# A change to a kernel

A Trainium2 kernel in Tile. Each change is traced through the code before it is run; then its result is given, and at the end why.

## The inputs

From the reference program:

~~~python
kernel_name = 'mk_conv_attn_hybrid_d2_conv_nchw256_c1d509'
~~~

The reference program's inputs, by name, type and shape:

~~~text
x: float32 [8, 256, 32, 32]
L0_conv_wq: float32 [4, 64, 64]
L0_conv_wk: float32 [4, 64, 64]
L0_conv_wv: float32 [4, 64, 64]
L0_conv_w_off_dw: float32 [64, 1, 6, 6]
L0_conv_b_off_dw: float32 [64]
L0_conv_w_off_pw: float32 [2, 64]
L0_conv_cpb_w1: float32 [64, 2]
L0_conv_cpb_b1: float32 [64]
L0_conv_cpb_w2: float32 [64, 64]
L0_conv_cpb_b2: float32 [64]
L0_conv_cpb_w3: float32 [1, 64]
L0_conv_cpb_b3: float32 [1]
L0_conv_w_out: float32 [256, 256]
L0_conv_b_out: float32 [256]
L1_attn_q_weight: float32 [256, 256]
L1_ffn_router_w: float32 [8, 256]
L1_ffn_w1: float32 [8, 256, 256]
L1_ffn_b1: float32 [8, 256]
L1_ffn_w2: float32 [8, 256, 256]
L1_ffn_b2: float32 [8, 256]
~~~

## The kernel

This version passes the check below. Parts that the changes do not touch are left out, as marked.

~~~python
from contextlib import ExitStack
import numpy as np
import concourse.bass as bass
import concourse.tile as tile
from concourse import mybir
from concourse._compat import with_exitstack
F32 = mybir.dt.float32
I32 = mybir.dt.int32
AF = mybir.ActivationFunctionType
ALU = mybir.AluOpType
AX = mybir.AxisListType
PSUM = bass.MemoryType.PSUM
P = 128
C = 256
H = W = 32
N = H * W
NJ = 64
KS = 6
E = 8
Q = 256
EPS = 1e-5
LARGE, SMALL = 256, 128
def tiles_of(slots):
    return (2 * N + E * (slots - 1)) // slots
TILES = tiles_of(SMALL) + 1
ROWS = max(tiles_of(LARGE) * LARGE, TILES * SMALL)
_PAR = [
# ... lines 28 to 31 left out
_CST = [
    ("ident", 128), ("gavg", 128), ("base", 128), ("basef", 128),
    ("gq", 1), ("cx", 1), ("cy", 8), ("rev", 8),
    ("one", 1), ("before", 128), ("full", 8), ("upto", E * E), ("tiles", TILES), ("form", 12),
]
def _columns(spec):
    at, out = 0, {}
    for name, n in spec:
        out[name] = slice(at, at + n)
        at += n
    return out, at
PAR, NPAR = _columns(_PAR)
CST, NCST = _columns(_CST)
STEPS = 128
TURNS = STEPS // 2
def second_form(b, table, n):
    return n % 2 == 1
def in_order(tc, free):
    last, loose = {}, {}
    def after(ins, before):
        tc.add_manual_dep(
            ins, before.name,
            mybir.DependencyInfo(mybir.DependencyClass.NoSync, mybir.DependencyReason.DATA),
            reason="in order",
        )
    for ins in tc.nc.cur_bb.bb.instructions:
        before, others = last.get(ins.engine), loose.setdefault(ins.engine, [])
        if before is not None and (ins.name in free or not others):
            after(ins, before)
        if ins.name in free:
            others.append(ins)
        else:
            for other in others:
                after(ins, other)
            others.clear()
            last[ins.engine] = ins
@with_exitstack
def tile_conv_attn_hybrid(ctx: ExitStack, tc: tile.TileContext, x, par, qw, w1, w2_, cst, out):
    nc = tc.nc
    NB = x.shape[0]
    cpool = ctx.enter_context(tc.tile_pool(name="const", bufs=1))
    one = ctx.enter_context(tc.tile_pool(name="one", bufs=1))
    small = ctx.enter_context(tc.tile_pool(name="small", bufs=2))
    t8 = ctx.enter_context(tc.tile_pool(name="t8", bufs=7))
    t2 = ctx.enter_context(tc.tile_pool(name="t2", bufs=11))
    hpool = ctx.enter_context(tc.tile_pool(name="h", bufs=1))
    w1pool = ctx.enter_context(tc.tile_pool(name="w1", bufs=2))
    w2pool = ctx.enter_context(tc.tile_pool(name="w2", bufs=2))
    abpool = ctx.enter_context(tc.tile_pool(name="ab", bufs=2))
    dram = ctx.enter_context(tc.tile_pool(name="dram", bufs=3, space=bass.MemoryType.DRAM))
    ps_s = ctx.enter_context(tc.tile_pool(name="ps_s", bufs=1, space=PSUM))
    ps_h = ctx.enter_context(tc.tile_pool(name="ps_h", bufs=2, space=PSUM))
    ps_a = ctx.enter_context(tc.tile_pool(name="ps_a", bufs=1, space=PSUM))
    ps_m = ctx.enter_context(tc.tile_pool(name="ps_m", bufs=2, space=PSUM))
    def big(name):
        return t8.tile([P, 2, N], F32, tag="t8", name=name)
    def low(name, shape=(P, 2, Q)):
        return t2.tile(list(shape), F32, tag="t2", name=name)
    def psum(name):
        return ps_m.tile([P, 512], F32, tag="ps", name=name)
    def tokens(name):
        return big(name).rearrange("p a (m d) -> p (a m) d", d=C)
    def acc(name):
        return ps_a.tile([P, 512], F32, tag="acc", name=name)
    attending = sorting = False
    def aside(name):
        return psum(name) if attending else acc(name)
    def xin(b):
        return x[b].rearrange("(k p) h w -> p k (h w)", p=P)
    xb0 = big("xb")
    nc.sync.dma_start(out=xb0, in_=xin(0))
    cs = cpool.tile([P, NCST], F32, name="cs")
    nc.scalar.dma_start(out=cs, in_=cst)
    pr_ = cpool.tile([P, NPAR], F32, name="pr_")
    nc.scalar.dma_start(out=pr_, in_=par)
    qwt = cpool.tile([P, 2, C], F32, name="qwt")
    nc.sync.dma_start(out=qwt, in_=qw.rearrange("(k p) e -> p k e", p=P))
    def par_(name):
        return pr_[:, PAR[name]]
    def cst_(name):
        return cs[:, CST[name]]
# ... lines 113 to 121 left out
    pwf = cpool.tile([P, 4, 32], F32, name="pwf")
    nc.vector.tensor_copy(pwf, pw.unsqueeze(2).to_broadcast([P, 4, 32]))
    frames = [cpool.tile([P, 36, 2, W + 2], F32, name=f"qp{n}") for n in range(2)]
    for qp in frames:
        nc.gpsimd.memset(qp, 0.0)
    c3s = [cpool.tile([P, 2, 2, 16], F32, name=f"c3{n}") for n in range(2)]
    for c3 in c3s:
        nc.gpsimd.memset(c3, 0.0)
    kvd = cpool.tile([P, 2, P], F32, name="kvd")
    nc.gpsimd.memset(kvd, 0.0)
    ncb2 = cpool.tile([P, 1], F32, name="ncb2")
    nc.vector.tensor_scalar(ncb2, par_("cb2"), -1.0, None, ALU.mult)
    lin_ = cpool.tile([P, 2], F32, name="lin_")
    lp = psum("lin")
# ... lines 136 to 138 left out
    lp = psum("lin")
# ... lines 140 to 142 left out
    lin = cpool.tile([P, 2, 12], F32, name="lin")
    nc.vector.tensor_scalar(lin[:, 0], cst_("form"), lp[:, 0:1], None, ALU.mult)
    nc.vector.tensor_scalar(lin[:, 1], cst_("form"), lp[:, 1:2], par_("cb3"), ALU.mult, ALU.add)
    def inside(qp, k, h):
        return qp.rearrange("p (f r) k x -> p r f k x", f=4)[:, 4 * h : 4 * h + 4, :, k, 1 : W + 1]
    def halves(h):
        return slice(h * 512, (h + 1) * 512)
    def quarter(q):
        return slice(q * Q, (q + 1) * Q)
    def run(steps):
        for _ in steps:
            pass
    xss = [nc.dram_tensor(f"xs{n}", [ROWS, C], F32, kind="Internal").ap() for n in range(2)]
    power = cpool.tile([P, 8], F32, name="power")
# ... lines 157 to 160 left out
    run0, run1, run2 = (cpool.tile([P, 14, E], F32, name=f"run{n}") for n in range(3))
# ... lines 162 to 164 left out
    ends = cpool.tile([P, 9], F32, name="ends")
    nc.vector.memset(ends, 0.0)
    def prep(b, xb, st):
        qp = frames[b % 2]
        stats = small.tile([P, 2, 2, 6], F32, name="stats")
        mv = small.tile([P, 2, 2], F32, name="mv")
        for k in range(2):
            for h in range(2):
                nc.vector.bn_stats(stats[:, k, h, :], xb[:, k, halves(h)])
            nc.vector.bn_aggr(mv[:, k, :], stats[:, k, :, :].rearrange("p h s -> p (h s)"))
            yield
        gm = aside("gm")
        nc.tensor.matmul(gm[:, 0:2], lhsT=cst_("gavg"), rhs=mv[:, :, 0], start=True, stop=True)
        gmean = small.tile([P, 2], F32, name="gmean")
        nc.vector.tensor_copy(gmean, gm[:, 0:2])
        dm = small.tile([P, 2], F32, name="dm")
        nc.vector.tensor_sub(dm, mv[:, :, 0], gmean)
        nc.vector.tensor_mul(dm, dm, dm)
        nc.vector.tensor_add(dm, dm, mv[:, :, 1])
        yield
        gv = aside("gv")
        nc.tensor.matmul(gv[:, 0:2], lhsT=cst_("gavg"), rhs=dm, start=True, stop=True)
        grs = small.tile([P, 2], F32, name="grs")
        nc.vector.tensor_scalar(grs, gv[:, 0:2], EPS, None, ALU.add)
        yield
        nc.gpsimd.tensor_tensor(grs, grs, power[:, 0:2], ALU.pow)
        yield
        xn = xb
        for k in range(2):
            nc.vector.tensor_scalar(
                xn[:, k, :], xb[:, k, :], gmean[:, k : k + 1], grs[:, k : k + 1], ALU.subtract, ALU.mult
            )
            yield
        for k in range(2):
            for h in range(2):
                qs = (aside if h else psum)("qs")
                nc.tensor.matmul(qs, lhsT=wq[:, k, :], rhs=xn[:, k, halves(h)], start=True, stop=True)
                nc.scalar.copy(inside(qp, k, h), qs.rearrange("p (r f x) -> p r f x", f=4, x=W))
            yield
        oc = one.tile([P, 16, 8], F32, name="oc")
        dw = par_("dw")
        for t in range(KS * KS):
            ky, kx = divmod(t, KS)
            row = (26, 0, 9, 18, 27, 1)[ky]
            tap = qp[:, row : row + 8].rearrange("p r k x -> p (r k) x")[:, :, kx : kx + 29 : 4]
            if t == 0:
                nc.vector.tensor_scalar(oc, tap, dw[:, 0:1], par_("dwb"), ALU.mult, ALU.add)
            else:
                nc.vector.scalar_tensor_tensor(oc, tap, dw[:, t : t + 1], oc, ALU.mult, ALU.add)
            if t % 3 == 2:
                yield
        nc.scalar.activation(oc, oc, AF.Gelu)
        oa = oc.rearrange("p (y k) x -> p k y x", k=2)
        yield
        op = aside("op")
        for g in range(2):
            for c in range(2):
                nc.tensor.matmul(
                    op.rearrange("p (c k g y x) -> p c k g y x", c=2, k=2, g=2, x=8)[:, c, :, g, :, :],
                    lhsT=pw[:, 2 * g + c : 2 * g + c + 1].to_broadcast([P, P]), rhs=oa, start=True, stop=True,
                )
        opf = psum("opf")
        nc.tensor.matmul(
            opf[:, 0:128].rearrange("p (k y x) -> p k y x", k=2, x=8),
            lhsT=pwf.rearrange("p a x -> p (a x)"), rhs=oa, start=True, stop=True,
        )
        gk = one.tile([P, 640], F32, name="gk")
# ... lines 232 to 234 left out
        for c in range(2):
            gc = gk[:, c * 256 : (c + 1) * 256].rearrange("p (n j) -> p n j", j=NJ)
            nc.vector.scalar_tensor_tensor(
                gc, gc, 4.0, base[:, c * NJ : (c + 1) * NJ].unsqueeze(1).to_broadcast([P, 4, NJ]), ALU.mult, ALU.add
            )
        nc.vector.scalar_tensor_tensor(gk[:, 512:640], gk[:, 512:640], 4.0, cst_("basef"), ALU.mult, ALU.add)
        nc.vector.tensor_scalar(gk, gk, 2.0 / 7.0, -1.0, ALU.mult, ALU.add)
        ft = one.tile([P, 2 * NJ], F32, name="ft")
        nc.vector.tensor_scalar(ft, gk[:, 512:640], -1.0, cst_("gq"), ALU.mult, ALU.add)
        yield
        fl = gk[:, 512:640]
        nc.scalar.activation(fl, ft, AF.Abs)
        nc.scalar.activation(fl, fl, AF.Ln, bias=1.0)
        yield
        nc.vector.tensor_scalar(ft, ft, 0.0, 2.0, ALU.is_ge, ALU.mult)
        nc.vector.scalar_tensor_tensor(ft, ft, -1.0, fl, ALU.add, ALU.mult)
        yield
        fp = aside("fp")
        nc.tensor.transpose(fp[:, 0:128], ft, ident)
        fr = ft.rearrange("p (c f) -> p c f", c=2)
        fpv = fp[:, 0:128].rearrange("p (g c x) -> p c g x", g=2, c=2)
        nc.vector.tensor_copy(fr[:, 0].rearrange("p (g x) -> p g x", g=2), fpv[:, 0])
        nc.vector.tensor_copy(
            fr[:, 1].rearrange("p (h g y) -> p h g y", h=2, g=2),
            fpv[:, 1].rearrange("p g (h y) -> p h g y", h=2),
        )
        fd = dram.tile([2, NJ, P], F32, name="fd")
# ... lines 262 to 270 left out
        yield
        nc.vector.tensor_scalar(gk[:, 0:512], gk[:, 0:512], 1.0, 16.0, ALU.add, ALU.mult)
        yield
        hx = gk[:, 0:256]
        nc.scalar.activation(hx, gk[:, 0:256], AF.Abs, bias=cst_("cx"))
        nc.scalar.activation(hx, hx, AF.Relu, bias=1.0, scale=-1.0)
        wt = big("wt")
        wt = wt.rearrange("p a (t f) -> p (a t) f", f=256)
# ... lines 279 to 281 left out
        yield
        for t in range(0, 10, 2):
            if t:
                w2_ = wt[:, t - 2 : t, :]
                nc.gpsimd.tensor_tensor(w2_, w2_, hx.unsqueeze(1).to_broadcast([P, 2, 256]), ALU.mult)
            if t < 8:
                tp = aside("tp")
                tpv = tp.rearrange("p (t k c) -> p t k c", k=2, c=P)
                for u in range(2):
                    for k in range(2):
                        nc.tensor.transpose(tpv[:, u, k, :], xn[:, k, (t + u) * P : (t + u + 1) * P], ident)
                nc.scalar.copy(xt[:, t : t + 2], tpv)
                for u in (t, t + 1):
                    nc.scalar.activation(wt[:, u, :], gk[:, 256:512], AF.Abs, bias=cy[:, u : u + 1])
                w2_ = wt[:, t : t + 2, :]
                nc.scalar.activation(w2_, w2_, AF.Relu, bias=1.0, scale=-1.0)
            yield
        st["sampled"] = True
        kv = aside("kv")
        for k in range(2):
            for t in range(8):
                nc.tensor.matmul(
                    kv[:, k * P : (k + 1) * P], lhsT=xt[:, t, k, :], rhs=wt[:, t, k * P : (k + 1) * P],
                    start=(t == 0), stop=(t == 7),
                )
        if b == 0:
            yield
        for g in range(2):
            d = slice(g * 64, (g + 1) * 64)
            nc.vector.tensor_copy(
                kvd[d].rearrange("p k (q g m) -> p k q g m", q=4, g=2)[:, :, :, g, :],
                kv[d, 0:256].rearrange("p (k j) -> p k j", k=2)[:, :, d].rearrange("p k (m q) -> p k q m", q=4),
            )
        yield
        kp = aside("kp")
        for k in range(2):
            nc.tensor.matmul(kp[:, k * P : (k + 1) * P], lhsT=wk[:, k, :], rhs=kvd[:, k, :], start=True, stop=True)
        for k in range(2):
            nc.tensor.matmul(
                kp[:, (2 + k) * P : (3 + k) * P], lhsT=kvd[:, k, :], rhs=wv[:, k, :], start=True, stop=True
            )
        kd = small.tile([P, 2, P], F32, name="kd")
        nc.vector.tensor_scalar(kd, kp[:, 0:256].rearrange("p (k j) -> p k j", k=2), 0.125, None, ALU.mult)
        vt = small.tile([P, 2, P], F32, name="vt")
        nc.vector.tensor_copy(vt, kp[:, 256:512].rearrange("p (k j) -> p k j", k=2))
        for kh in range(4):
            ch = c3[:, kh // 2, kh % 2]
            f = 4 * min(b, 2) + kh
            nc.vector.tensor_scalar(ch, ch, lin[:, 0, f : f + 1], lin[:, 1, f : f + 1], ALU.mult, ALU.add)
        st.update(kd=kd, vt=vt, qp=qp, c3=c3)
        yield
    def terms(b, k, h, part):
        number = 4 * k + 2 * h + part
        fd = sts[b]["fd"].rearrange("k (s r) f -> k r s f", r=2)
        ta = abpool.tile([P, 16, 2, 32], F32, name="ta")
        nb = abpool.tile([P, 16, 2, 16], F32, name="nb")
        nc_ = abpool.tile([P, 2, 8, 16], F32, name="nc")
        taf = ta.rearrange("p s g x -> p s (g x)")
        nbf = nb.rearrange("p s g y -> p s (g y)")
        ss = slice(part * 16, (part + 1) * 16)
        for r in range(2):
            rs = slice(64 * r, 64 * r + 64)
            nc.sync.dma_start(out=taf[rs], in_=fd[k, r, ss, 0:64].partition_broadcast(64))
            nc.sync.dma_start(out=nbf[rs], in_=fd[k, r, ss, 64 + 32 * h : 96 + 32 * h].partition_broadcast(64))
        def scale():
            nc.scalar.activation(taf, taf, AF.Identity, bias=par_("cb1"), scale=par_("w1x"))
            nc.vector.tensor_scalar(nbf, nbf, par_("w1y"), -1.0, ALU.mult, ALU.mult)
        def second():
            cps = [psum("cp") for _ in range(2)]
            for r, g in ((0, 0), (1, 1), (0, 1), (1, 0)):
                rs, gs = slice(64 * r, 64 * r + 64), slice(64 * g, 64 * g + 64)
                nc.tensor.matmul(
                    cps[r][gs, 0:128], lhsT=par_("w2")[rs, gs], rhs=nb[rs, 1::2, g, :],
                    start=True, stop=True, tile_position=(64 * r, 64 * g),
                )
            for r in range(2):
                nc.scalar.activation(
                    nc_[:, r].rearrange("p s y -> p (s y)"), cps[r][:, 0:128], AF.Identity, bias=ncb2,
                )
        return (ta, nb, nc_, b, number), scale, second
    def first_layer(terms_, n):
        ta, nb, nc_, of, number = terms_
        h1 = hpool.tile([P, 2, 16, W], F32, name="h1", bufs=6)
        a = ta[:, n].unsqueeze(2).to_broadcast([P, 2, 16, W])
        b = nb[:, n].unsqueeze(3).to_broadcast([P, 2, 16, W])
        if second_form(of, number, n):
            nc.vector.tensor_tensor(h1, a, b, ALU.max)
            return h1, nc_[:, :, n // 2]
        nc.gpsimd.tensor_tensor(h1, a, b, ALU.subtract)
        return h1, None
    def rectify(h1, nc_):
        if nc_ is None:
            nc.scalar.activation(h1, h1, AF.Relu)
    def second_layer(h1, nc_):
        h2p = ps_h.tile([P, 2, 512], F32, tag="h2p", name="h2p")
        for r, g in ((0, 0), (1, 1), (0, 1), (1, 0)):
            rs, gs = slice(64 * r, 64 * r + 64), slice(64 * g, 64 * g + 64)
            nc.tensor.matmul(
                h2p[gs, r, :], lhsT=par_("w2")[rs, gs], rhs=h1[rs, g].rearrange("p y x -> p (y x)"),
                start=True, stop=True, tile_position=(64 * r, 64 * g),
            )
        h2 = hpool.tile([P, 2, 512], F32, name="h2", bufs=6)
# ... lines 384 to 391 left out
    def third_layer(st, k, h, part, h2s):
        if part == 0:
            st["sim"] = ps_s.tile([P, 512], F32, tag="sim", name="sim")
# ... lines 395 to 409 left out
        ss = low("ss", (P, 512))
# ... lines 411 to 415 left out
    def softmax(st, k, h, ss, o, bank):
        ex = low("ex", (P, 4, 128))
        def each_head(src, op, name):
            part = small.tile([P, 32], F32, name=name + "p")
            nc.vector.tensor_reduce(part, src.rearrange("p c (j m) -> p (c j) m", m=16), AX.X, op)
            head = small.tile([P, 8], F32, name=name)
            nc.vector.tensor_reduce(
                head.rearrange("p (c g) -> p c g", g=2),
                part.rearrange("p (c q g) -> p c g q", q=4, g=2), AX.X, op,
            )
            return head
        def combine(src, head, op):
            for c in range(4):
                nc.vector.tensor_tensor(
                    ex[:, c].rearrange("p (q g m) -> p q g m", q=4, g=2),
                    src[:, c].rearrange("p (q g m) -> p q g m", q=4, g=2),
                    head[:, 2 * c : 2 * c + 2].unsqueeze(1).unsqueeze(3).to_broadcast([P, 4, 2, 16]), op,
                )
        def turn(src, name):
            tp = bank(name)
            for i in range(4):
                nc.tensor.transpose(tp[:, i * P : (i + 1) * P], src[:, i * P : (i + 1) * P], ident)
            return tp
        lt = turn(ss, "lt").rearrange("p (c j) -> p c j", j=128)
        combine(lt, each_head(lt, ALU.max, "mx"), ALU.subtract)
        yield False
        nc.scalar.activation(ex, ex, AF.Exp)
        yield True
        sm = each_head(ex, ALU.add, "sm")
        nc.vector.reciprocal(sm, sm)
        combine(ex, sm, ALU.mult)
        yield False
        at = low("at", (P, 512))
        nc.scalar.copy(at, turn(ex.rearrange("p c j -> p (c j)"), "at_"))
        yield False
        ov = bank("ov")
        nc.tensor.matmul(ov, lhsT=st["vt"][:, k, :], rhs=at, start=True, stop=True)
        nc.vector.tensor_copy(o[:, k, halves(h)], ov)
        yield False
    def statistics(src, mv):
        s6 = small.tile([P, 6], F32, name="ls6")
        nc.vector.bn_stats(s6, src)
        nc.vector.bn_aggr(mv, s6)
    def factors(mv, n):
        rs = small.tile([P, n], F32, name="lrs")
        nc.vector.tensor_scalar(rs, mv[:, :, 1], EPS, None, ALU.add)
        sh = small.tile([P, n], F32, name="lsh")
        nc.vector.tensor_scalar(sh, mv[:, :, 0], -1.0, None, ALU.mult)
        yield
        nc.gpsimd.tensor_tensor(rs, rs, power[:, 0:n], ALU.pow)
        nc.gpsimd.tensor_tensor(sh, sh, rs, ALU.mult)
        yield
        return rs, sh
    def normalize(src, dst, m0, by):
        rs, sh = by
        for m in range(rs.shape[1]):
            nc.scalar.activation(
                dst[:, m0 + m, :], src[:, m0 + m, :], AF.Identity, bias=sh[:, m : m + 1], scale=rs[:, m : m + 1]
            )
    def attention(b, st, o, rt):
        nonlocal attending
        x = xres.pop(b)
        x1, tt, tn, qt = None, None, None, None
        def residual_bias(h):
            for k in range(2):
                xh = x[:, k, halves(h)]
                nc.scalar.activation(xh, xh, AF.Identity, bias=par_("bo")[:, k : k + 1])
        def to_query(h):
            nonlocal x1, tt, tn, qt
            if h == 0:
                x1 = tokens("x1")
            for pair in (2 * h, 2 * h + 1):
                wp = psum("wp").rearrange("p (u c) -> p u c", u=2)
                for u in range(2):
                    ts = slice((2 * pair + u) * P, (2 * pair + u + 1) * P)
# ... lines 491 to 502 left out
            mv = small.tile([P, 4, 2], F32, name="lmv")
# ... lines 504 to 534 left out
        xu = dram.tile([N, C], F32, name="xu")
        uns = []
        def finish(q):
            mv = small.tile([P, 2, 2], F32, name="lmv2")
            for u in range(2):
                statistics(x1[:, 2 * q + u, :], mv[:, u, :])
            by = yield from factors(mv, 2)
            normalize(x1, ut, 2 * q, by)
            yield
            tp = psum("bp").rearrange("p (k i) -> p k i", k=2)
            for k in range(2):
                for u in range(2):
                    nc.tensor.transpose(
                        tp[:, k, u * P : (u + 1) * P], ut[:, 2 * q + u, k * P : (k + 1) * P], ident
                    )
            un = low("un")
            nc.scalar.copy(un, tp)
            uns.append(un)
            yield
            pair = slice(2 * q, 2 * q + 2)
            nc.gpsimd.tensor_tensor(x1[:, pair, :], x1[:, pair, :], ut[:, pair, :], ALU.add)
            nc.sync.dma_start(out=xu.rearrange("(m p) c -> p m c", p=P)[:, pair, :], in_=x1[:, pair, :])
            if q % 2:
                lq = psum("lq")
                for k in range(2):
                    for p_ in (q - 1, q):
                        nc.tensor.matmul(
                            lq[32 * p_ : 32 * p_ + 32, 0:Q], lhsT=rw[:, k, :], rhs=uns[p_][:, k, :],
                            start=(k == 0), stop=(k == 1), tile_position=(0, 32 * p_),
                        )
                rows = slice(32 * q - 32, 32 * q + 32)
                nc.scalar.copy(lqs[rows], lq[rows, 0:Q])
                yield
        finishing = []
        def others():
            for f in list(finishing):
                if next(f, f) is f:
                    finishing.remove(f)
        def slots(todo, last):
            sg = None
            for n in range(len(todo) + 1):
                sg_, sg = sg, None
                if n < len(todo):
                    q, mp = todo[n]
                    ap = psum("ap").rearrange("p (u i) -> p u i", u=2)
                    for u in range(2):
                        m0 = (2 * mp + u) * P
                        for k in range(2):
                            nc.tensor.matmul(
                                ap[:, u, :], lhsT=tn[:, k, m0 : m0 + P], rhs=qt[:, k, quarter(q)],
                                start=(k == 0), stop=(k == 1),
                            )
                    sg = low("sg")
                    nc.scalar.activation(sg, ap, AF.Sigmoid)
                if sg_ is not None:
                    q, mp = todo[n - 1]
                    first = n == 1 or todo[n - 2][0] != q
                    end = n == len(todo) or todo[n][0] != q
                    if first:
                        vp = acc("vp").rearrange("p (i c) -> p i c", i=2)
                    for u in range(2):
                        for i in range(2):
                            nc.tensor.matmul(
                                vp[:, i, :], lhsT=sg_[:, u, i * P : (i + 1) * P], rhs=tt[:, 2 * mp + u, :],
                                start=(first and u == 0 and i == 0), stop=(end and u == 1), skip_group_check=True,
                            )
                    if end:
                        xs = x1[:, 2 * q : 2 * q + 2, :]
                        nc.vector.tensor_tensor(xs, xs, vp, ALU.add)
                        if last:
                            finishing.append(finish(q))
                yield
        def upper():
            nonlocal attending
            residual_bias(0)
            yield
            yield from to_query(0)
            attending = True
            yield from slots([(q, mp) for q in range(2) for mp in range(2)], False)
            attending = False
        def rest():
            nonlocal attending, sorting, ut, lqs
            for n, _ in enumerate(softmax(st, 1, 1, st["last"], o, psum)):
                if n == 1:
                    residual_bias(1)
# ... lines 620 to 638 left out
            for n in range(16):
# ... lines 640 to 646 left out
                tc.add_to_no_dep_group(group, sent.ins)
                sents.add(sent.ins.name)
                yield
            rt.update(xs=xs, xu=xu)
            mixtures.append((b, experts(b, rt)))
        return upper(), rest()
    def route(lqs, rt, slots_):
        def wide(a):
            return a.unsqueeze(2).to_broadcast([P, 8, E])
        def held(name, shape, dtype=F32):
            return small.tile(list(shape), dtype, name=name)
        revv = rev.unsqueeze(1).to_broadcast([P, 8, E])
        bank = acc("lp")
        def part(n, size=64):
            a = bank[:, Q + 64 * n : Q + 64 * n + size]
            return a.rearrange("p (m e) -> p m e", e=E) if size == 64 else a
        for c in range(2):
            nc.tensor.transpose(bank[:, c * P : (c + 1) * P], lqs[:, c * P : (c + 1) * P], ident)
        lg = part(0)
        nc.vector.tensor_copy(
            lg.rearrange("p (q c) e -> p q c e", c=2),
            bank[:, 0:Q].rearrange("p (c q e) -> p q c e", c=2, q=4)[:, :, :, 0:E],
        )
        def pick(name):
            m = one.tile([P, 8], F32, name="m" + name)
            nc.vector.tensor_reduce(m, lg, AX.X, ALU.max)
            eq, first = part(1), part(2, 8)
            nc.vector.tensor_tensor(eq, lg, wide(m), ALU.is_equal)
            nc.vector.tensor_tensor(eq, eq, revv, ALU.mult)
            nc.vector.tensor_reduce(first, eq, AX.X, ALU.max)
            oh = one.tile([P, 8, E], F32, name="oh" + name)
            nc.vector.tensor_tensor(oh, wide(first), revv, ALU.is_equal)
            return m, oh
        m1, oh1 = pick("1")
        yield
        nc.vector.scalar_tensor_tensor(lg, oh1, -1e30, lg, ALU.mult, ALU.add)
        m2, oh2 = pick("2")
        nc.vector.tensor_tensor(chosen[:, 0:8], oh1, oh2, ALU.add)
        nc.vector.tensor_tensor(m1, m1, m2, ALU.subtract)
        yield
        ws = [held(f"weight{c}", (P, 8)) for c in range(2)]
        nc.scalar.activation(m1, m1, AF.Tanh, scale=0.5)
        sums = one.tile([P, 9, E], F32, name="sums")
        nc.vector.tensor_tensor(run1[:, 4:13], run0[:, 4:13], run0[:, 3:12], ALU.add)
        nc.vector.tensor_tensor(run2[:, 4:13], run1[:, 4:13], run1[:, 2:11], ALU.add)
        nc.vector.tensor_tensor(sums, run2[:, 4:13], run2[:, 0:9], ALU.add)
        yield
        cnt = psum("cnt")[:, 0:72].rearrange("p (m e) -> p m e", e=E)
        nc.tensor.matmul(cnt, lhsT=cst_("before"), rhs=chosen, start=True, stop=False, skip_group_check=True)
        nc.tensor.matmul(cnt, lhsT=cst_("one").to_broadcast([P, P]), rhs=sums, start=False, stop=True, skip_group_check=True)
        most = N // slots_
        need = bank[:, Q + 64 : Q + 64 + 8 * most].rearrange("p (e n) -> p e n", e=E)
        nc.vector.tensor_tensor(
            need, cnt[:, 8, :].unsqueeze(2).to_broadcast([P, E, most]),
            cst_("full")[:, :: slots_ // SMALL].unsqueeze(1).to_broadcast([P, E, most]), ALU.is_gt,
        )
        many = one.tile([P, E], F32, name="many")
        nc.vector.tensor_reduce(many, need, AX.X, ALU.add)
        nc.vector.tensor_tensor(
            part(1), many.unsqueeze(1).to_broadcast([P, E, E]), cst_("upto").rearrange("p (e f) -> p e f", e=E), ALU.mult
        )
        nc.vector.tensor_reduce(ends[:, 1:9], part(1), AX.X, ALU.add)
        for c in range(2):
            nc.vector.tensor_scalar(ws[c], m1, 0.5 - c, 0.5, ALU.mult, ALU.add)
        yield
        at = part(3)
        nc.vector.scalar_tensor_tensor(
            at, ends[:, 0:8].unsqueeze(1).to_broadcast([P, 8, E]), float(slots_), cnt[:, 0:8, :], ALU.mult, ALU.add
        )
        place = one.tile([P, 2, 8], F32, name="place")
        for c, oh in enumerate((oh1, oh2)):
            nc.vector.tensor_tensor(part(1), at, oh, ALU.mult)
            nc.vector.tensor_reduce(place[:, c], part(1), AX.X, ALU.add)
        slot = held("slot", (P, 2, 8), I32)
        nc.vector.tensor_copy(slot, place)
        yield
        which = bank[:, 0 : TILES * (E - 1)].rearrange("p (t e) -> p t e", e=E - 1)
        nc.vector.tensor_tensor(
            which, ends[:, 1:8].unsqueeze(1).to_broadcast([P, TILES, E - 1]),
            cst_("tiles").unsqueeze(2).to_broadcast([P, TILES, E - 1]), ALU.is_le,
        )
        whose = one.tile([P, TILES], F32, name="whose")
        nc.vector.tensor_reduce(whose, which, AX.X, ALU.add)
        expert = held("expert", (P, TILES), I32)
        nc.vector.tensor_copy(expert, whose)
        yield
        rt.update(slot=slot, expert=expert, w=ws)
    def experts(b, rt):
        xs = rt["xs"]
        slots_ = LARGE if b == NB - 1 else SMALL
        several = LARGE // slots_
        rounds = -(-tiles_of(slots_) // several)
        yv = dram.tile([rounds * LARGE, C], F32, name=f"ys{slots_}")
        rows, tokens_, first, second = {}, {}, {}, {}
        def at(t):
            return slice(t * LARGE, (t + 1) * LARGE)
        def fetch(t):
            rows[t] = low("xl")
            nc.sync.dma_start(out=rows[t], in_=xs[at(t), :].rearrange("(s p) c -> p s c", p=P))
        def weights(t, pool, width, w, name):
            f = pool.tile([P, 2, width], F32, name=name)
            for u in range(several):
                n = t * several + u
                e = nc.sync.value_load(rt["expert"][0:1, n : n + 1], min_val=0, max_val=E - 1)
                nc.sync.dma_start(out=f[:, u, :], in_=w[bass.ds(e, 1)].rearrange("e p c -> (e p) c"))
            return f
# ... lines 753 to 755 left out
        first[0] = weights(0, w1pool, 2 * C + 2, w1, "w1")
        yield
        for n in range(rounds + 2):
# ... lines 759 to 774 left out
            if 1 <= n <= rounds:
# ... lines 776 to 786 left out
                for f in range(2):
                    for u in range(several):
                        us = slice(u * slots_, (u + 1) * slots_)
                        nc.scalar.activation(
                            ht[:, f, us], hp[:, f, us], AF.Gelu, bias=f1[:, u, 2 * C + f : 2 * C + f + 1]
                        )
            if n + 1 < rounds:
                first[n + 1] = weights(n + 1, w1pool, 2 * C + 2, w1, "w1")
            if n < rounds:
                xl = rows.pop(n)
                tp = aside("tp").rearrange("p (k i) -> p k i", k=2)
                for k in range(2):
                    for s in range(2):
                        nc.tensor.transpose(tp[:, k, s * P : (s + 1) * P], xl[:, s, k * P : (k + 1) * P], ident)
                tokens_[n] = xg = low("xg")
                nc.scalar.copy(xg, tp)
            if n < rounds + 1:
                yield
        sums.append((b, combine(b, rt, yv)))
    def combine(b, rt, yv):
        xu, slot = rt["xu"], rt["slot"]
        got, xc = {}, {}
        for n in range(22):
            if n >= 8 and n % 4 == 0:
                xl = xc.pop(n // 4 - 2)
                tp = psum("op").rearrange("p (k i) -> p k i", k=2)
                for k in range(2):
                    for u in range(2):
# ... lines 815 to 836 left out
    class Side:
        def __init__(self, prep_steps):
            self.prep, self.waiting, self.busy, self.left = prep_steps, [], True, True
        def step(self):
            busy = False
            if self.waiting and not (sorting and self.busy):
                busy = self.busy
                self.busy = next(self.waiting[0], None)
                if self.busy is None:
                    self.waiting.pop(0)
                    self.busy = True
            if self.left and not busy and not sorting:
                self.left = next(self.prep, self) is not self
        def finish(self):
            while self.left or self.waiting:
                self.step()
    sts, os_, xres = [{} for _ in range(NB)], {}, {}
    first = prep(0, xb0, sts[0])
    while "fd" not in sts[0]:
        next(first)
    total = NB * STEPS
    table, scale, second = terms(0, 0, 0, 0)
    while "sampled" not in sts[0]:
        next(first)
    scale()
    second()
    h1s = [first_layer(table, n) for n in range(4)]
    for h in h1s:
        rectify(*h)
    run(first)
    h2s, side = [], None
    mains, mixtures, sums = [], [], []
    def place(t):
        b, s = divmod(t, STEPS)
        return b, s // 64, s // 32 % 2
    def logits(t):
        b, k, h = place(t)
        ss = third_layer(sts[b], k, h, t // 4 % 8, h2s[:4])
        del h2s[:4]
        if ss is None:
            return None
        if (k, h) == (0, 0):
            os_[b] = big("o")
        if (k, h) == (1, 1):
            sts[b]["last"] = ss
        else:
            return softmax(sts[b], k, h, ss, os_[b], aside)
    def residual(b):
        xres[b] = big("x")
        nc.sync.dma_start(out=xres[b], in_=xin(b))
    def advance(what):
        for steps in list(what):
            if next(steps[1], what) is what:
                what.remove(steps)
    def mix(b, i):
        of = mixtures[0][0] if mixtures else NB
        if of == b - 2 and b < NB - 1:
            due = i in (24, 26) or i > 26 and i % 2 and i not in (35, 37, 39, 59, 61, 63)
        elif of == b - 3:
            due = i == 9
        else:
            due = b == NB - 1 and (i >= TURNS - 2 if of == b - 1 else of < b and i > 9 and (i % 2 or i % 3 == 0))
        if due:
            step(mixtures)
    def step(what):
        if what and next(what[0][1], what) is what:
            what.pop(0)
    for n in range(NB * TURNS):
        b, i = divmod(n, TURNS)
        if i == 0:
            steps = iter(())
            if b + 1 < NB:
                xb = big("xb")
                nc.sync.dma_start(out=xb, in_=xin(b + 1))
                steps = prep(b + 1, xb, sts[b + 1])
            side = Side(steps)
        if b == 0 and i in (8, 16):
            nc.sync.dma_start(
                out=xss[i // 8 - 1].rearrange("(t p) c -> p t c", p=P),
                in_=zero.unsqueeze(1).to_broadcast([P, ROWS // P, C]),
            )
        if i == 46:
            residual(b)
        coming_ = (n // 8 + 1) * 16
        if coming_ < total and n % 8 == 0:
            b_, k_, h_ = place(coming_)
            coming, scale, second = terms(b_, k_, h_, coming_ // 16 % 2)
        if n % 8 == 6 and coming_ < total:
            table = coming
        new = []
        if n + 2 < NB * TURNS:
            new = [first_layer(table, (2 * n + 4 + r) % 16) for r in range(2)]
        h1s += new
        h2s += [second_layer(*h1s.pop(0)) for _ in range(2)]
        for h in new:
            rectify(*h)
        ready = n % 2 == 0 and n and logits(2 * n - 1)
        if coming_ < total:
            if n % 8 == 3:
                scale()
            elif n % 8 == 4:
                second()
        if i > 4:
            side.step()
        if ready:
            side.waiting.append(ready)
        if i == 0 and b:
            mains.append((b, below))
        elif i == 53:
            above, below = attention(b, sts[b], os_.pop(b), {})
            mains.append((b, above))
        advance(mains)
        mix(b, i)
        step(sums)
        if i == TURNS - 1:
            side.finish()
    logits(total - 1)
    mains.append((b, below))
    n = sorted_ = 0
    while mains:
# ... lines 957 to 967 left out
def _blocks(mats):
    a = np.zeros((P, len(mats) // 2, P), np.float32)
    for n, m in enumerate(mats):
        k, g = divmod(n, 2)
        a[g * 64 : (g + 1) * 64, k, g * 64 : (g + 1) * 64] = m
    return a.reshape(P, -1)
def _params(i):
    def twice(a):
        a = np.asarray(a).reshape(64, -1)
        return np.concatenate([a, a], 0)
# ... lines 978 to 1004 left out
def _constants():
# ... lines 1006 to 1008 left out
    cols = {
# ... lines 1010 to 1012 left out
        "basef": np.tile(grid[(p // 32) % 2], (1, 2)),
# ... lines 1014 to 1021 left out
        "tiles": np.broadcast_to(np.arange(TILES)[None, :], (P, TILES)),
# ... lines 1023 to 1030 left out
def arrays_of(inputs):
    i = {k: np.asarray(v) for k, v in inputs.items()}
    def rows(a):
        return a.reshape(E, 2, P, C).transpose(0, 2, 1, 3).reshape(E, P, 2 * C)
    b1 = i["L1_ffn_b1"].reshape(E, 2, P).transpose(0, 2, 1)
    return {
        "in_x": i["x"], "in_par": _params(i), "in_qw": i["L1_attn_q_weight"],
        "in_w1": np.concatenate([rows(i["L1_ffn_w1"]), b1], 2),
        "in_w2": np.concatenate([rows(i["L1_ffn_w2"]), np.broadcast_to(i["L1_ffn_b2"][:, None], (E, P, C))], 2),
        "in_cst": _constants(),
    }
def kernel(**inputs):
# ... lines 1043 to 1046 left out
    args = [
        nc.dram_tensor(name, a.shape, mybir.dt.from_np(a.dtype), kind="ExternalInput").ap()
        for name, a in arrays.items()
    ]
    out = nc.dram_tensor("out_x", arrays["in_x"].shape, F32, kind="ExternalOutput").ap()
# ... lines 1052 to 1056 left out
~~~

## The check

Each version is built for the chip and then run in the instruction-level simulator with its race detector on. The run must end, and the outputs must be finite and agree with the reference within bounds. A version can fail by a data race, a semaphore race, a deadlock, NaN or inf, wrong values, a read of memory that it has not written, or a refusal by the build. The simulator fills memory that was never written with NaN and refuses most reads of bytes that still belong to an earlier tile. Tile gives a tile its slot at its first write; tiles of one tag take their slots in the order in which the code first writes them, while other ready work may be reordered; a deadlock over slots is found when the kernel is built.

## Change 1, to the kernel above

~~~diff
--- before.py
+++ after.py
@@ -91,11 +91,10 @@
         return ps_m.tile([P, 512], F32, tag="ps", name=name)
     def tokens(name):
         return big(name).rearrange("p a (m d) -> p (a m) d", d=C)
-    def acc(name):
-        return ps_a.tile([P, 512], F32, tag="acc", name=name)
-    attending = sorting = False
-    def aside(name):
-        return psum(name) if attending else acc(name)
+    still = ps_a.tile([P, 512], F32, tag="still", name="still")
+    held_nb = still[:, 0:256].rearrange("p (s g y) -> p s g y", g=2, y=16)
+    shared = still[:, 256:512]
+    attending = sorting = convolving = False
     def xin(b):
         return x[b].rearrange("(k p) h w -> p k (h w)", p=P)
     xb0 = big("xb")
@@ -173,7 +172,7 @@
                 nc.vector.bn_stats(stats[:, k, h, :], xb[:, k, halves(h)])
             nc.vector.bn_aggr(mv[:, k, :], stats[:, k, :, :].rearrange("p h s -> p (h s)"))
             yield
-        gm = aside("gm")
+        gm = psum("gm")
         nc.tensor.matmul(gm[:, 0:2], lhsT=cst_("gavg"), rhs=mv[:, :, 0], start=True, stop=True)
         gmean = small.tile([P, 2], F32, name="gmean")
         nc.vector.tensor_copy(gmean, gm[:, 0:2])
@@ -182,7 +181,7 @@
         nc.vector.tensor_mul(dm, dm, dm)
         nc.vector.tensor_add(dm, dm, mv[:, :, 1])
         yield
-        gv = aside("gv")
+        gv = psum("gv")
         nc.tensor.matmul(gv[:, 0:2], lhsT=cst_("gavg"), rhs=dm, start=True, stop=True)
         grs = small.tile([P, 2], F32, name="grs")
         nc.vector.tensor_scalar(grs, gv[:, 0:2], EPS, None, ALU.add)
@@ -197,11 +196,13 @@
             yield
         for k in range(2):
             for h in range(2):
-                qs = (aside if h else psum)("qs")
+                qs = psum("qs")
                 nc.tensor.matmul(qs, lhsT=wq[:, k, :], rhs=xn[:, k, halves(h)], start=True, stop=True)
                 nc.scalar.copy(inside(qp, k, h), qs.rearrange("p (r f x) -> p r f x", f=4, x=W))
             yield
-        oc = one.tile([P, 16, 8], F32, name="oc")
+        nonlocal convolving
+        convolving = True
+        oc = shared[:, 0:128].rearrange("p (y x) -> p y x", x=8)
         dw = par_("dw")
         for t in range(KS * KS):
             ky, kx = divmod(t, KS)
@@ -213,10 +214,11 @@
                 nc.vector.scalar_tensor_tensor(oc, tap, dw[:, t : t + 1], oc, ALU.mult, ALU.add)
             if t % 3 == 2:
                 yield
-        nc.scalar.activation(oc, oc, AF.Gelu)
-        oa = oc.rearrange("p (y k) x -> p k y x", k=2)
-        yield
-        op = aside("op")
+        oa = one.tile([P, 2, 8, 8], F32, name="oa")
+        nc.scalar.activation(oa.rearrange("p k y x -> p y k x"), oc.rearrange("p (y k) x -> p y k x", k=2), AF.Gelu)
+        convolving = False
+        yield
+        op = psum("op")
         for g in range(2):
             for c in range(2):
                 nc.tensor.matmul(
@@ -249,7 +251,7 @@
         nc.vector.tensor_scalar(ft, ft, 0.0, 2.0, ALU.is_ge, ALU.mult)
         nc.vector.scalar_tensor_tensor(ft, ft, -1.0, fl, ALU.add, ALU.mult)
         yield
-        fp = aside("fp")
+        fp = psum("fp")
         nc.tensor.transpose(fp[:, 0:128], ft, ident)
         fr = ft.rearrange("p (c f) -> p c f", c=2)
         fpv = fp[:, 0:128].rearrange("p (g c x) -> p c g x", g=2, c=2)
@@ -285,7 +287,7 @@
                 w2_ = wt[:, t - 2 : t, :]
                 nc.gpsimd.tensor_tensor(w2_, w2_, hx.unsqueeze(1).to_broadcast([P, 2, 256]), ALU.mult)
             if t < 8:
-                tp = aside("tp")
+                tp = psum("tp")
                 tpv = tp.rearrange("p (t k c) -> p t k c", k=2, c=P)
                 for u in range(2):
                     for k in range(2):
@@ -297,7 +299,7 @@
                 nc.scalar.activation(w2_, w2_, AF.Relu, bias=1.0, scale=-1.0)
             yield
         st["sampled"] = True
-        kv = aside("kv")
+        kv = psum("kv")
         for k in range(2):
             for t in range(8):
                 nc.tensor.matmul(
@@ -313,7 +315,7 @@
                 kv[d, 0:256].rearrange("p (k j) -> p k j", k=2)[:, :, d].rearrange("p k (m q) -> p k q m", q=4),
             )
         yield
-        kp = aside("kp")
+        kp = psum("kp")
         for k in range(2):
             nc.tensor.matmul(kp[:, k * P : (k + 1) * P], lhsT=wk[:, k, :], rhs=kvd[:, k, :], start=True, stop=True)
         for k in range(2):
@@ -358,13 +360,16 @@
                 nc.scalar.activation(
                     nc_[:, r].rearrange("p s y -> p (s y)"), cps[r][:, 0:128], AF.Identity, bias=ncb2,
                 )
-        return (ta, nb, nc_, b, number), scale, second
+        def hold(half):
+            nc.scalar.copy(held_nb[:, 4 * half : 4 * half + 4], nb[:, 8 * half + 1 : 8 * half + 8 : 2])
+        return (ta, nb, nc_, b, number), scale, second, hold
     def first_layer(terms_, n):
         ta, nb, nc_, of, number = terms_
         h1 = hpool.tile([P, 2, 16, W], F32, name="h1", bufs=6)
         a = ta[:, n].unsqueeze(2).to_broadcast([P, 2, 16, W])
         b = nb[:, n].unsqueeze(3).to_broadcast([P, 2, 16, W])
         if second_form(of, number, n):
+            b = held_nb[:, n // 2].unsqueeze(3).to_broadcast([P, 2, 16, W])
             nc.vector.tensor_tensor(h1, a, b, ALU.max)
             return h1, nc_[:, :, n // 2]
         nc.gpsimd.tensor_tensor(h1, a, b, ALU.subtract)
@@ -473,7 +478,6 @@
                 dst[:, m0 + m, :], src[:, m0 + m, :], AF.Identity, bias=sh[:, m : m + 1], scale=rs[:, m : m + 1]
             )
     def attention(b, st, o, rt):
-        nonlocal attending
         x = xres.pop(b)
         x1, tt, tn, qt = None, None, None, None
         def residual_bias(h):
@@ -571,9 +575,8 @@
                 if next(f, f) is f:
                     finishing.remove(f)
         def slots(todo, last):
-            sg = None
+            sgs = []
             for n in range(len(todo) + 1):
-                sg_, sg = sg, None
                 if n < len(todo):
                     q, mp = todo[n]
                     ap = psum("ap").rearrange("p (u i) -> p u i", u=2)
@@ -584,25 +587,27 @@
                                 ap[:, u, :], lhsT=tn[:, k, m0 : m0 + P], rhs=qt[:, k, quarter(q)],
                                 start=(k == 0), stop=(k == 1),
                             )
+                if n and n % 2 == 0:
+                    q = todo[n - 1][0]
+                    vp = psum("vp").rearrange("p (i c) -> p i c", i=2)
+                    for s in range(2):
+                        for u in range(2):
+                            for i in range(2):
+                                nc.tensor.matmul(
+                                    vp[:, i, :], lhsT=sgs[s][:, u, i * P : (i + 1) * P],
+                                    rhs=tt[:, 2 * todo[n - 2 + s][1] + u, :],
+                                    start=(s == u == i == 0), stop=(s == u == 1), skip_group_check=True,
+                                )
+                    sgs.clear()
+                if n < len(todo):
                     sg = low("sg")
                     nc.scalar.activation(sg, ap, AF.Sigmoid)
-                if sg_ is not None:
-                    q, mp = todo[n - 1]
-                    first = n == 1 or todo[n - 2][0] != q
-                    end = n == len(todo) or todo[n][0] != q
-                    if first:
-                        vp = acc("vp").rearrange("p (i c) -> p i c", i=2)
-                    for u in range(2):
-                        for i in range(2):
-                            nc.tensor.matmul(
-                                vp[:, i, :], lhsT=sg_[:, u, i * P : (i + 1) * P], rhs=tt[:, 2 * mp + u, :],
-                                start=(first and u == 0 and i == 0), stop=(end and u == 1), skip_group_check=True,
-                            )
-                    if end:
-                        xs = x1[:, 2 * q : 2 * q + 2, :]
-                        nc.vector.tensor_tensor(xs, xs, vp, ALU.add)
-                        if last:
-                            finishing.append(finish(q))
+                    sgs.append(sg)
+                if n and n % 2 == 0:
+                    xs = x1[:, 2 * q : 2 * q + 2, :]
+                    nc.vector.tensor_tensor(xs, xs, vp, ALU.add)
+                    if last and (n == len(todo) or todo[n][0] != q):
+                        finishing.append(finish(q))
                 yield
         def upper():
             nonlocal attending
@@ -656,10 +661,11 @@
         def held(name, shape, dtype=F32):
             return small.tile(list(shape), dtype, name=name)
         revv = rev.unsqueeze(1).to_broadcast([P, 8, E])
-        bank = acc("lp")
+        assert not convolving
         def part(n, size=64):
-            a = bank[:, Q + 64 * n : Q + 64 * n + size]
+            a = shared[:, 64 * n : 64 * n + size]
             return a.rearrange("p (m e) -> p m e", e=E) if size == 64 else a
+        bank = psum("lp")
         for c in range(2):
             nc.tensor.transpose(bank[:, c * P : (c + 1) * P], lqs[:, c * P : (c + 1) * P], ident)
         lg = part(0)
@@ -695,7 +701,7 @@
         nc.tensor.matmul(cnt, lhsT=cst_("before"), rhs=chosen, start=True, stop=False, skip_group_check=True)
         nc.tensor.matmul(cnt, lhsT=cst_("one").to_broadcast([P, P]), rhs=sums, start=False, stop=True, skip_group_check=True)
         most = N // slots_
-        need = bank[:, Q + 64 : Q + 64 + 8 * most].rearrange("p (e n) -> p e n", e=E)
+        need = shared[:, 64 : 64 + 8 * most].rearrange("p (e n) -> p e n", e=E)
         nc.vector.tensor_tensor(
             need, cnt[:, 8, :].unsqueeze(2).to_broadcast([P, E, most]),
             cst_("full")[:, :: slots_ // SMALL].unsqueeze(1).to_broadcast([P, E, most]), ALU.is_gt,
@@ -720,7 +726,7 @@
         slot = held("slot", (P, 2, 8), I32)
         nc.vector.tensor_copy(slot, place)
         yield
-        which = bank[:, 0 : TILES * (E - 1)].rearrange("p (t e) -> p t e", e=E - 1)
+        which = shared[:, 0 : TILES * (E - 1)].rearrange("p (t e) -> p t e", e=E - 1)
         nc.vector.tensor_tensor(
             which, ends[:, 1:8].unsqueeze(1).to_broadcast([P, TILES, E - 1]),
             cst_("tiles").unsqueeze(2).to_broadcast([P, TILES, E - 1]), ALU.is_le,
@@ -794,7 +800,7 @@
                 first[n + 1] = weights(n + 1, w1pool, 2 * C + 2, w1, "w1")
             if n < rounds:
                 xl = rows.pop(n)
-                tp = aside("tp").rearrange("p (k i) -> p k i", k=2)
+                tp = psum("tp").rearrange("p (k i) -> p k i", k=2)
                 for k in range(2):
                     for s in range(2):
                         nc.tensor.transpose(tp[:, k, s * P : (s + 1) * P], xl[:, s, k * P : (k + 1) * P], ident)
@@ -855,11 +861,13 @@
     while "fd" not in sts[0]:
         next(first)
     total = NB * STEPS
-    table, scale, second = terms(0, 0, 0, 0)
+    table, scale, second, hold = terms(0, 0, 0, 0)
     while "sampled" not in sts[0]:
         next(first)
     scale()
     second()
+    for half in range(2):
+        hold(half)
     h1s = [first_layer(table, n) for n in range(4)]
     for h in h1s:
         rectify(*h)
@@ -880,7 +888,7 @@
         if (k, h) == (1, 1):
             sts[b]["last"] = ss
         else:
-            return softmax(sts[b], k, h, ss, os_[b], aside)
+            return softmax(sts[b], k, h, ss, os_[b], psum)
     def residual(b):
         xres[b] = big("x")
         nc.sync.dma_start(out=xres[b], in_=xin(b))
@@ -920,7 +928,7 @@
         coming_ = (n // 8 + 1) * 16
         if coming_ < total and n % 8 == 0:
             b_, k_, h_ = place(coming_)
-            coming, scale, second = terms(b_, k_, h_, coming_ // 16 % 2)
+            coming, scale, second, hold = terms(b_, k_, h_, coming_ // 16 % 2)
         if n % 8 == 6 and coming_ < total:
             table = coming
         new = []
@@ -936,6 +944,9 @@
                 scale()
             elif n % 8 == 4:
                 second()
+                hold(0)
+            elif n % 8 == 6:
+                hold(1)
         if i > 4:
             side.step()
         if ready:
~~~

### Trace

1. The hunks, in order.
 - `acc`/`aside` go. `still` takes the only bank of `ps_a` for the whole kernel: columns 0:256 are `held_nb`, 256:512 are `shared`. `convolving` is new.
 - prep: `gm`, `gv`, `qs`, `op`, `fp`, `tp`, `kv`, `kp` move to tag `ps` of `ps_m` (2 slots). `oc` moves to `shared`, and Gelu writes a new SBUF tile `oa`.
 - terms: new `hold(half)`, a ScalarE copy from `nb` to `held_nb`. `first_layer` reads `held_nb` for odd n.
 - attention: one `nonlocal` dropped. slots: `vp` moves to `ps`, one bank per pair of `sg`.
 - route: an assert; `part`, `need`, `which` go to `shared`; the transposes go to `psum("lp")`.
 - experts `tp` and softmax's bank go to `ps`.
 - main: `hold` before the loop for both halves, then at n%8==4 and n%8==6.

2. PSUM space. `ps_s` 1 bank, `ps_h` 2 × 4 KiB = 4 banks, `ps_a` 1, `ps_m` 2: 8 of 8, as before. `held_nb` is 8·2·16 = 256 columns. The space fits.

3. Operand rules. `hold` writes fp32 to PSUM from ScalarE, which is allowed. The max takes `ta` from SBUF and `held_nb` from PSUM; the Trainium skill's PSUM page allows VectorE one tensor input from PSUM, and this is one. `oc` in place takes `tap` from SBUF and `oc` from PSUM, again one. In route, `scalar_tensor_tensor(lg, oh1...)` uses one PSUM input, but `pick` has `eq = is_equal(lg, wide(m))` with `m` in `one`, `eq*revv`: one PSUM input each. `need` reads `cnt` only, since `cst_` is SBUF. `at` reads `ends` and `cnt`: one. These are legal.

4. Does `held_nb` get overwritten too soon? Turn n makes table rows (2n+4+r)%16. For n%8 = 0..7 the odd rows are 5, 7, 9, 11, 13, 15, 1, 3, so the `held_nb` indices are 2, 3, 4, 5, 6, 7, 0, 1. `hold(0)` at n%8==4 writes 0:4; old index 3 was read at 1, and new index 0 is read at 6. `hold(1)` at n%8==6 writes 4:8; old index 7 was read at 5, and new index 4 comes at the next 2. Source rows 1:8:2 are 1,3,5,7 and 9:16:2 are 9..15, four each. `scale()` at 3 precedes both. The values match, and Tile tracks the accesses within the bank.

5. Slots of tag `ps` inside prep. `gm`, `gv`, `qs`, `tp`, `fp` are each read before the next yield. `op` and `opf` are live together, two slots; the lines that fill `gk` are left out, but the loop after them already reads `gk`, so the evacuation is before it. One tile remains that spans a yield: `kv`. The code is `st["sampled"] = True`, `kv = psum("kv")`, sixteen matmuls, then `if b == 0: yield`, and only afterwards `nc.vector.tensor_copy(kvd[d]..., kv[d, 0:256]...)`.

6. What is issued during that yield? `while "sampled" not in sts[0]: next(first)` ends exactly there, with `kv` written and unread. The order that follows is:
 - `scale()`: ScalarE on `taf`, VectorE on `nbf`.
 - `second()`: `cps = [psum("cp") for _ in range(2)]`; PE writes cps[0] at (0,0), cps[1] at (1,1), then (0,1), (1,0); then two ScalarE activations read them.
 - `hold(0)`, `hold(1)`: ScalarE.
 - `first_layer` n = 0..3: GpSimd for 0 and 2, VectorE max for 1 and 3.
 - rectify, then `run(first)`: the VectorE copies of `kv`.

7. Can `cps[1]` get a slot? Tag `ps` has two. `kv` holds one; the last `tp` (t=6) frees the other after its ScalarE copy. cps[0] takes that one. cps[1] needs either cps[0] or `kv` released. cps[0] is released after its activation, which needs PE's (0,1) matmul, issued behind (1,1) that writes cps[1]. So cps[1] waits for the release of `kv`, that is for the two `kvd` copies on VectorE.

8. Can VectorE reach the `kvd` copies early? `in_order` gives each instruction an edge to the one before it on its engine, except those in `free`; the only printed names gathered are `sents`, in rest. Its call lies in lines left out, but the function has no other purpose. So the `kvd` copies come after the max for n = 1 and n = 3. The n=1 max now reads `held_nb[:, 0]`, written by `hold(0)` on ScalarE. `hold(0)` comes, in ScalarE order, after the two activations that read cps[0] and cps[1].

9. The ring closes: write of cps[1] → release of `kv` → `kvd` copy (VectorE) → max n=1 (VectorE order) → `hold(0)` → activation of `cps` (ScalarE order) → write of cps[1]. Did the old version have it? There `kv` was `aside`, hence the `acc` bank, so both `ps` slots were free for `cps`; and the max read `nb` in SBUF, needing only `scale()`. Both links are new.

10. slots(): at n=2, `ap` and `vp` hold both slots; PE writes `vp` after the slot of the earlier `ap` is freed by its sigmoid, already issued. Then sigmoid and add free them. Each even trip from n=2 on reads the `sgs` of two trips; todo pairs share q. `start` only at s=u=i=0 clears the bank once, and the i=1 half then overwrites. Sums over mp in two additions are fine. At most two `sg` are live, though for longer.

11. `shared` between prep and route: `oc` lives over twelve yields, guarded by `assert not convolving`, and `sorting` stops prep in `Side.step`. Where rest calls route and sets `sorting` is left out, so whether the assert can fire stays open. `nonlocal attending` in upper and rest resolves to the outer function. Leftover uses of `aside` in hidden lines cannot be judged, and the hunks appear to cover them.

12. Ranking. The slot ring of step 9 arises in the prologue, on every schedule that keeps program order per engine, and would be found at the build as a deadlock over slots. The only thing traced before it is the assert, with no printed evidence that it fires. The forecast is a deadlock, resting on the in-order edges being applied.

Verdict before the run: it deadlocks (chance of passing: 7 in 100).

### Result

The version deadlocked.

~~~text
DeadlockException: Deadlock detected!
Tile cp_320 (needed by I-322, InstMatmult from kernel.py::355) is waiting for a slot of tag 'ps' of pool 'ps_m' (bufs=2); all of that tag's slots are held by cp_319, kv_300.
Tile ta_570 (needed by I-573, InstDMACopy from kernel.py::346) is waiting for a slot of tag 'ta' (without tag= or offset=, a tile's tag is its name) of pool 'ab' (bufs=2); all of that tag's slots are held by ta_248, ta_356.
If the tiles on a line above must be live at the same time, raise bufs= for their tag or give some of them another tag.
  line 1063, in kernel: with tile.TileContext(nc) as tc:
~~~

## Trying a fix

Steps 5 to 9 found it: `kv_300` stays unread across the `b == 0` yield, beside `cp_319`, so `cp_320` gets no slot; `ta_570` likely just queues behind. The repair can leave both `ps` slots to `second()`, so the yield belongs before `kv`.

~~~diff
--- before.py
+++ after.py
@@ -300,4 +300,6 @@
             yield
         st["sampled"] = True
+        if b == 0:
+            yield
         kv = psum("kv")
         for k in range(2):
@@ -307,6 +309,4 @@
                     start=(t == 0), stop=(t == 7),
                 )
-        if b == 0:
-            yield
         for g in range(2):
             d = slice(g * 64, (g + 1) * 64)
~~~

`kv` is now first written after both `cp` tiles and read before the next yield, so no wait points backwards; the count of yields is unchanged. The message came at the exit of `TileContext`, after the whole code was traced, so the assert held. Open risks are `cnt`, which still spans a yield, two `sg` tiles in tag `t2`, and `shared` between prep and route. A pass is likelier than not. Chance of passing: 80 in 100.

The patched version deadlocked.

~~~text
DeadlockException: Deadlock detected!
Tile gs_23388 (needed by I-23391, InstDMACopy from kernel.py::838) is waiting for a slot of tag 't2' of pool 't2' (bufs=11); all of that tag's slots are held by ex_23029, gs_23129, ht_23354, sg_23179, sg_23312, un_23294, xc_22800, xc_23127, xg_23385, xl_23190, xl_23322.
Tile at__23429 (needed by I-23430, InstMatmult from kernel.py::442) is waiting for a slot of tag 'ps' of pool 'ps_m' (bufs=2); all of that tag's slots are held by cp_23419, cp_23420.
If the tiles on a line above must be live at the same time, raise bufs= for their tag or give some of them another tag.
  line 1063, in kernel: with tile.TileContext(nc) as tc:
~~~

### A second try, on top of the first

The first fault is gone: no `kv` is named, and a second one that it hid now shows. `gs_23388` finds all eleven `t2` slots held, among them `sg_23179` and `sg_23312`. Change 1 makes `slots` consume its sigmoids at the even trip after a pair, so both cross the yield after an odd trip; the kernel before carried one. In-order readers of both come after `gs_23388`. `at__23429` likely only queues behind, as the `cp` readers stall. A repair must carry at most one `sg` over a yield without `vp` spanning one. Multiplying the pair at the odd trip, behind its sigmoid, does that; a twelfth slot would need 2 KiB per partition that the printed lines cannot vouch for. `finish` keeps its trip.

~~~diff
--- before.py
+++ after.py
@@ -588,6 +588,9 @@
                                 start=(k == 0), stop=(k == 1),
                             )
-                if n and n % 2 == 0:
-                    q = todo[n - 1][0]
+                if n < len(todo):
+                    sg = low("sg")
+                    nc.scalar.activation(sg, ap, AF.Sigmoid)
+                    sgs.append(sg)
+                if n % 2:
                     vp = psum("vp").rearrange("p (i c) -> p i c", i=2)
                     for s in range(2):
@@ -596,17 +599,12 @@
                                 nc.tensor.matmul(
                                     vp[:, i, :], lhsT=sgs[s][:, u, i * P : (i + 1) * P],
-                                    rhs=tt[:, 2 * todo[n - 2 + s][1] + u, :],
+                                    rhs=tt[:, 2 * todo[n - 1 + s][1] + u, :],
                                     start=(s == u == i == 0), stop=(s == u == 1), skip_group_check=True,
                                 )
                     sgs.clear()
-                if n < len(todo):
-                    sg = low("sg")
-                    nc.scalar.activation(sg, ap, AF.Sigmoid)
-                    sgs.append(sg)
-                if n and n % 2 == 0:
                     xs = x1[:, 2 * q : 2 * q + 2, :]
                     nc.vector.tensor_tensor(xs, xs, vp, ALU.add)
-                    if last and (n == len(todo) or todo[n][0] != q):
-                        finishing.append(finish(q))
+                elif n and last and (n == len(todo) or todo[n][0] != todo[n - 1][0]):
+                    finishing.append(finish(todo[n - 1][0]))
                 yield
         def upper():
~~~

After an odd trip no `sg` is live and after an even one a single `sg`, never more than before change 1, so the eleven slots should suffice: at the reported point two holders go. `ap` is read before `vp` is written, and `vp` is read before the yield. The left-out `todo` in `rest` must have even length with pairs sharing q, as change 1 already assumed. `shared` and a later slot ring stay as risks. Chance of passing: 82 in 100.

The patched version passed the check.

The pass confirms both patches together: the yield before `kv`, and no pair of `sg` tiles over a yield. The second patch had no run alone, and the patched version was not run on a chip. It cures both slot faults and keeps `vp` in `ps`, one bank per pair. It gives up an overlap: no later `ap` matmuls stand between a pair's second sigmoid and its `vp` matmuls. "A repair must carry at most one `sg`" is too strong: `bufs=` of `t2` is another place. "The yield belongs before `kv`" is too strong as well: after the two `kvd` copies it would also leave `second()` both slots, not run. The `todo` of `rest` is left out: an odd length would index past `sgs` at the last trip, so the build bears out the even length; that its pairs share q is not printed. How the wait of `gs_23388` holds back the `vp` matmuls also rests on left-out lines of `combine`; that link, and the place of `at__23429` in it, is inferred.

## Why change 1 failed

The deciding rule, from the code and the message: a slot is free only after its tile's last reader, while `in_order` keeps each engine in traced order (its call is not printed). Before the change, `kv` had the `acc` bank and the max read `nb` in SBUF.

The second fault follows the same rule in pool `t2`: a tile kept over a yield counts against `bufs` for all that other code allocates in that gap. There the old trip order left a single sigmoid tile waiting.

On a chip. The build stops while the instructions are being ordered, so no program exists and nothing reaches a chip.

The trace in hindsight. Steps 5 to 9 decided the first fault, and the first message bears them out. Step 8 rested on the unprinted call of `in_order` and its `free` set; the results fit it. Step 10 saw that two `sg` are live for longer but did not count what else holds `t2` over that yield; the second message names both among the eleven holders, and the build passes once they no longer cross that yield. It also assumed that each pair in the todo list of rest shares q, which rests on left-out lines. Step 11 left the assert open; the patched version keeps it and passes. Step 3 looked at `cnt` in route only as an operand, not at its slot: it is a `ps` tile held over a yield. The patched version still holds it there and passes.

To carry over. When a tile moves to a tag that other code also allocates from, or is kept for one yield longer, find every yield between its write and its last read, and count the slots that the code traced in that gap needs. Then follow the per-engine order from the waiting write back to the release, including any new copy that an earlier instruction on the releasing engine now reads.
